# A change to a kernel

A Trainium2 kernel in raw Bass. Each change is traced through the code before it is run; then its result is given, and at the end why.

## The inputs

From the reference program:

~~~python
kernel_name = 'mk_pixart_seq_d1_seqx_r2_222b25'
~~~

The reference program's inputs, by name, type and shape:

~~~text
x: float32 [16, 256, 512]
cond_1024: float32 [16, 512]
ctx_1024: float32 [16, 256, 512]
L0_xcond_ln1_w: float32 [1024, 512]
L0_xcond_ln1_b: float32 [1024]
L0_xcond_ln2_w: float32 [1024, 512]
L0_xcond_ln2_b: float32 [1024]
L0_xcond_ln3_w: float32 [1024, 512]
L0_xcond_ln3_b: float32 [1024]
L0_xcond_qkv_w: float32 [1536, 512]
L0_xcond_sa_out_w: float32 [512, 512]
L0_xcond_q_w: float32 [512, 512]
L0_xcond_k_w: float32 [512, 512]
L0_xcond_v_w: float32 [512, 512]
L0_xcond_ca_out_w: float32 [512, 512]
L0_xcond_ffn_w1: float32 [2048, 512]
L0_xcond_ffn_b1: float32 [2048]
L0_xcond_ffn_w2: float32 [512, 2048]
L0_xcond_ffn_b2: float32 [512]
~~~

## The kernel

This version passes the check below. Parts that the changes do not touch are left out, as marked.

~~~python
from contextlib import ExitStack
import concourse.bass as bass
import numpy as np
from concourse import mybir
F32 = mybir.dt.float32
F32R = mybir.dt.float32r
ACT = mybir.ActivationFunctionType
ALU = mybir.AluOpType
AX = mybir.AxisListType
P = 128
EPS = 1e-5
ROPE_BASE = 10000.0
class Queue:
    def __init__(self, sem):
        self.sem, self.count, self.items = sem, 0, []
    def put(self, make, *tickets, signal=True):
        self.items.append((tickets, make, self.sem if signal else None, 1))
        self.count += 1 if signal else 0
        return (self.sem, self.count) if signal else None
    def dma(self, make, slot, *tickets):
        slot.count += 16
        self.items.append((tickets, make, slot.sem, 16))
        return (slot.sem, slot.count)
    def wait(self, *tickets):
        self.items.append((tickets, None, None, 0))
    def play(self, eng):
        reached = {}
        for tickets, make, sem, step in self.items:
# ... lines 29 to 32 left out
            if make is not None:
                ins = make(eng)
                if sem is not None:
                    ins.then_inc(sem, step)
# ... lines 37 to 39 left out
class Pace:
    def __init__(self):
        self.now, self.waiting = 0.0, []
    def later(self, delay, step):
        self.waiting.append((self.now + delay, len(self.waiting), step))
        self.waiting.sort(key=lambda w: w[0])
    def spend(self, us):
        end = self.now + us
        while self.waiting and self.waiting[0][0] <= end:
            due, _, step = self.waiting.pop(0)
            self.now = max(self.now, due)
            step()
        self.now = end
    def flush(self):
        while self.waiting:
            self.spend(max(0.0, self.waiting[0][0] - self.now))
def block_kernel(nc, x, condT, ctxT, lnT, lnb, attnT, w1T, b1, w2T, b2, cos, sin, pick, ident_in, x1, x2, out):
    B, L, D = x.shape
    HALF = cos.shape[1]
    HD = 2 * HALF
    H = D // HD
    F = b1.shape[1] * P
    KC = D // P
    T = L // P
    HG = H // 2
    FC = F // P
    SCALE = float(HD) ** -0.5
    ROWS = 3 * HD
    MROWS = ROWS + 2 * HG
    VW = HD + 1
    OH = 4
    N_ITEMS = 2 * B
    with ExitStack() as whole:
# ... lines 73 to 76 left out
        ident = keep("ident", [P, P])
        gb = keep("gb", [P, 3, 2 * KC, B])
        neg_half = keep("neg_half", [P, 4])
        w_hi, w_lo = (keep(f"w_{part}", [P, 4 * KC, D], F32R) for part in ("hi", "lo"))
        pe, act, dve, pool, sp = (Queue(sem(n)) for n in ("pe_done", "act_done", "dve_done", "pool_done", "sp_done"))
        slots = {}
        pace = Pace()
        def slot(name):
            if name not in slots:
                slots[name] = Slot(sem(name))
            return slots[name]
        def run(queues):
            with nc.Block() as block:
                @block.tensor
                def _(eng):
                    pe.play(eng)
                @block.scalar
                def _(eng):
                    act.play(eng)
                @block.vector
                def _(eng):
                    dve.play(eng)
                @block.gpsimd
                def _(eng):
                    pool.play(eng)
                @block.sync
                def _(eng):
                    sp.play(eng)
# ... lines 105 to 115 stand in the diff
            pick_sb = sb("pick_sb", [P, HG])
            sin_sb = sb("sin_sb", [P, T, 2, HALF])
            xn = sb("xn", [P, T, D])
            res = sb("res", [P, T, D])
            stats = sb("stats", [P, T, 6])
            mv = sb("mv", [P, T, 2])
            rstd_in = sb("rstd_in", [P, T])
            rstd = sb("rstd", [P, T])
            xT = sb("xT", [P, KC, L])
            x_hi = sb("x_hi", [P, KC, L], F32R)
            x_lo = sb("x_lo", [P, KC, L], F32R)
            ctx_hi = sb("ctx_hi", [P, KC, L], F32R)
# ... lines 128 to 138 stand in the diff
            maxT = sb("maxT", [2 * HG, L], F32R)
            NP = 3
            prob = sb("prob", [P, NP, T, L])
            rden = sb("rden", [P, OH, T])
            o_sb = sb("o_sb", [P, T, D])
            o_hi = sb("o_hi", [P, KC, L], F32R)
            o_lo = sb("o_lo", [P, KC, L], F32R)
# ... lines 146 to 150 left out
            NB = 3
            ps_g = psum("ps_g", NB)
            GEMM = 3 * KC * 0.216
            SETTLE = 0.6
            loaded_small = {
# ... lines 156 to 162 left out
            last = {}
            bank_reader = [None] * NB
            bank_turn = [0]
            def take_bank():
                n = bank_turn[0] % NB
                bank_turn[0] += 1
                free = bank_reader[n]
                assert free != "taken"
                bank_reader[n] = "taken"
                return n, free
            x_loaded, res_loaded, stored = {}, {}, {}
            def load_x(i):
                layer, b = divmod(i, B)
                src = x if layer == 0 else x1
                x_loaded[i] = sp.dma(lambda e: e.dma_start(xn[:, :, :], src[b].rearrange("(t p) d -> p t d", p=P)),
                                     slot("x_in"), last.get("xn_read"), stored.get((layer - 1, b)))
            def load_res(i):
                layer, b = divmod(i, B)
                src = x if layer == 0 else x1
                res_loaded[i] = sp.dma(lambda e: e.dma_start(res[:, :, :], src[b].rearrange("(t p) d -> p t d", p=P)),
                                       slot("res_in"), stored.get(divmod(i - 1, B)), stored.get((layer - 1, b)))
            gb_ready = {}
            def modulation(n):
                s = {}
                def chunk(c):
# ... lines 188 to 202 stand in the diff
                            ln_b[:, n, :].unsqueeze(2).broadcast_to([P, 2 * KC, B]), ALU.add), done, loaded_small["lnb"])
                        bank_reader[bank] = added
                        gb_ready[n] = dve.put(lambda e: e.tensor_scalar(
# ... lines 206 to 217 stand in the diff
                    hi = act.put(lambda e: e.activation(w_hi[:, row, :], w_raw[:, r, :], ACT.Copy), got, row_free[row])
                    lo = dve.put(lambda e: e.tensor_tensor(
                        w_lo[:, row, :], w_raw[:, r, :], w_hi[:, row, :].bitcast(F32), ALU.subtract), hi)
                    raw_free[r] = lo
                    row_ready[name] = lo
                return split
# ... lines 224 to 230 stand in the diff
                        split()
                        loading[0] -= 1
                        load_rows()
                    pace.later(2.5, finish)
            def load_weight(layer, m):
                n = MATS.index(m)
                rows_to_load.extend(((layer, m, c), n * KC + c, attnT[layer, n, c * P:(c + 1) * P, :], lambda raw: raw)
                                    for c in range(KC))
                load_rows()
# ... lines 240 to 251 stand in the diff
                    seen = dve.put(lambda e, t=t: e.bn_stats(stats[:, t, :], xn[:, t, :]), x_loaded[i])
                for t in range(T):
                    agg = dve.put(lambda e, t=t: e.bn_aggr(mv[:, t, :], stats[:, t, :]), seen)
                shifted = dve.put(lambda e: e.tensor_scalar(rstd_in[:, :], mv[:, :, 1], EPS, None, ALU.add), agg)
                root = pool.put(lambda e: e.tensor_tensor(rstd[:, :], rstd_in[:, :], neg_half[:, 0:T], ALU.pow), shifted)
                def scale():
                    for t in range(T):
                        last["xn"] = dve.put(lambda e, t=t: e.tensor_scalar(
                            xn[:, t, :], xn[:, t, :], mv[:, t, 0:1], rstd[:, t:t + 1], ALU.subtract, ALU.mult), root)
                pace.later(2.5, scale)
            def turn_x(i, half):
                layer, b = divmod(i, B)
                n, free = take_bank()
                for c in range(2):
                    for t in range(T):
                        k = 2 * half + c
                        done = pe.put(lambda e, c=c, t=t, k=k: e.transpose(
                            ps_g[:, n, c * L + t * P:c * L + (t + 1) * P], xn[:, t, k * P:(k + 1) * P], ident[:, :]),
                            last["xn"], loaded_small["ident"], free)
                last["xn_read"] = done
                if half == 1 and i + 1 < N_ITEMS:
                    load_x(i + 1)
                for c in range(2):
                    k = 2 * half + c
                    full = act.put(lambda e, c=c, k=k: e.activation(
                        xT[:, k, :], ps_g[:, n, c * L:(c + 1) * L], ACT.Identity,
                        bias=gb[:, layer, KC + k, b:b + 1], scale=gb[:, layer, k, b:b + 1]),
                        done, gb_ready[layer], last.get("xT"))
                bank_reader[n] = full
# ... lines 281 to 292 stand in the diff
                full = sp.dma(lambda e: e.dma_start(xT[:, :, :], ctxT[b].rearrange("(c p) l -> p c l", p=P)), slot("ctx_in"),
                              last["xT"])
                pieces = [slice(2 * half, 2 * half + 2) for half in range(2)]
                def split():
# ... lines 297 to 309 stand in the diff
                    if c == 0:
                        s["bank"] = take_bank()
                    n, free = s["bank"]
                    for j, (a, w) in enumerate(((hi, w_hi), (hi, w_lo), (lo, w_hi))):
# ... lines 314 to 392 stand in the diff
                hi, lo = (ctx_hi, ctx_lo) if layer else (x_hi, x_lo)
# ... lines 394 to 403 stand in the diff
            out_reader = [None]
            max_ready = {}
            o_ready, maxes_read, mixed = {}, {}, {}
            def scores(G, j):
                n = j % 2
                ring = G % NG
                for t in range(T):
                    done = pe.put(lambda e, t=t: e.matmul(
                        ps_s[:, n, t * L:(t + 1) * L], qT[0:ROWS, ring, j, t * P:(t + 1) * P], kT[0:ROWS, ring, j, :],
# ... lines 413 to 416 left out
                if j == HG - 1:
                    found = score_reader[n]
                    parts = max_parts
                    def halve():
                        hi = dve.put(lambda e: e.tensor_copy(parts[:, :, 0, :].bitcast(F32R), neg_max[G % 2][:, :, :]),
                                     found, last.get("max_parts"))
                        maxes_read[G] = dve.put(lambda e: e.tensor_tensor(
                            parts[:, :, 1, :], neg_max[G % 2][:, :, :], parts[:, :, 0, :], ALU.subtract), hi)
                    pace.later(0.0, halve)
                    pace.later(1.6, lambda: spread_max(G))
            def spread_max(G):
                n, free = take_bank()
                for t in range(T):
                    done = pe.put(lambda e, t=t: e.transpose(
                        ps_g[0:2 * HG, n, t * P:(t + 1) * P], max_parts[:, t, :, :].rearrange("p s h -> p (s h)"), ident[:, :]),
                        maxes_read[G], free, signal=t == T - 1)
# ... lines 433 to 439 stand in the diff
                n, p = j % 2, (G * HG + j) % NP
                ring = G % NG
                for t in range(T):
# ... lines 443 to 450 stand in the diff
                return probT_reader[n]
            def mix(G, j, weighed):
                i, g = divmod(G, 2)
                h = g * HG + j
                p = (G * HG + j) % NP
# ... lines 456 to 467 left out
                if o == OH - 1:
                    got = ps_o[:, 0, 0:OH * T * VW].rearrange("p (h t w) -> p h t w", t=T, w=VW)
# ... lines 470 to 476 left out
            o_split_ready = {}
            def turn_o(i, half):
                assert mixed[i] == H
                n, free = take_bank()
                for c in range(2):
                    k = 2 * half + c
                    for t in range(T):
                        done = pe.put(lambda e, c=c, t=t, k=k: e.transpose(
                            ps_g[:, n, c * L + t * P:c * L + (t + 1) * P], o_sb[:, t, k * P:(k + 1) * P], ident[:, :]),
                            o_ready[i], free, signal=(c, t) == (1, T - 1))
                last["o_read"] = done
# ... lines 488 to 494 stand in the diff
                def after(n, done):
                    added = dve.put(lambda e: e.tensor_tensor(res[:, t, :], ps_g[:, n, :], res[:, t, :], ALU.add),
                                    done, res_loaded[i])
                    bank_reader[n] = added
                    last["o_split"] = done
                    if t == T - 1:
# ... lines 501 to 585 stand in the diff
            def head(n):
                return divmod(n, HG)
            def fill_some(fill, state, goal):
                while fill and state[0] + fill[0][0] / 2 <= goal and (len(fill[0]) < 3 or fill[0][2]()):
                    cost, step = fill.pop(0)[:2]
                    step()
                    pace.spend(cost)
                    state[0] += cost
            for G in range(2 * N_ITEMS):
                i, g = divmod(G, 2)
                fill = list(second_step(i) if g else first_step(i))
                total = sum(f[0] for f in fill)
# ... lines 598 to 614 stand in the diff
            for k in range(N_HEADS_ALL - HG - LAG, N_HEADS_ALL + 1):
                if k < N_HEADS_ALL:
                    weighed[k] = weigh(*head(k))
# ... lines 618 to 626 stand in the diff
            for t in range(T):
                for cost, step, _ in out_proj(N_ITEMS - 1, t):
                    step()
                    pace.spend(cost)
            pace.flush()
            run(queues)
        with ExitStack() as stage:
            def sb(name, shape, dt=F32):
                return stage.enter_context(nc.sbuf_tensor(name, shape, dt))
            U = 4 * P
            UT = U // P
# ... lines 638 to 647 stand in the diff
            b2_sb = sb("b2_sb", [P, D])
            xn = sb("f_xn", [P, UT, D])
            res = sb("f_res", [P, UT, D])
            stats = sb("f_stats", [P, UT, 6])
            mv = sb("f_mv", [P, UT, 2])
# ... lines 653 to 655 left out
            xT = sb("f_xT", [P, U])
            x_hi = [sb(f"f_x_hi{i}", [P, KC, U], F32R) for i in range(2)]
            x_lo = [sb(f"f_x_lo{i}", [P, KC, U], F32R) for i in range(2)]
# ... lines 659 to 665 left out
            sp_b = [sp.dma(lambda e: e.dma_start(b1_sb[:, :], b1), slot("b1_in")),
                    sp.dma(lambda e: e.dma_start(b2_sb[:, :], b2.partition_broadcast(P)), slot("b2_in"))]
            half_set = dve.put(lambda e: e.memset(half_sb[:, :], -0.5))
            state = {"xn_read": None, "xT_read": None, "bank": [None, None], "turn": 0, "sent": ()}
            x_loaded, res_loaded = {}, {}
            def load(u, dst, name, *free):
                per = U // L
                return [sp.dma(lambda e, j=j: e.dma_start(
# ... lines 674 to 690 stand in the diff
                hi = act.put(lambda e: e.activation(w_h, raw[r][:, :], ACT.Copy), raw_loaded[k])
                w_ready[list(place)[k]] = f_raw_free[r] = dve.put(
# ... lines 693 to 699 stand in the diff
            def norm_unit(u):
                for t in range(UT):
                    dve.put(lambda e, t=t: e.bn_stats(stats[:, t, :], xn[:, t, :]), *x_loaded[u])
                s = (dve.sem, dve.count)
                for t in range(UT):
                    a = dve.put(lambda e, t=t: e.bn_aggr(mv[:, t, :], stats[:, t, :]), s)
                shifted = dve.put(lambda e: e.tensor_scalar(rstd_in[:, :], mv[:, :, 1], EPS, None, ALU.add), a)
# ... lines 707 to 738 left out
            def up(u, c):
# ... lines 740 to 753 left out
                hi = act.put(lambda e: e.activation(h_hi[r][:, :], h_sb[f][:, :], ACT.Copy), g, h_reader[r])
                lo = dve.put(lambda e: e.tensor_tensor(h_lo[r][:, :], h_sb[f][:, :], h_hi[r][:, :].bitcast(F32), ALU.subtract),
# ... lines 756 to 759 left out
            def down(u, c):
                r, ready = h_ready[u, c]
# ... lines 762 to 772 left out
                if c == FC - 1:
                    per = U // L
                    state["sent"] = [sp.dma(lambda e, j=j: e.dma_start(
                        out[u * per + j].rearrange("(t p) d -> p t d", p=P), res[:, j * T:(j + 1) * T, :]),
                        slot(f"f_x_out{j}"), y_reader[(j + 1) * T - 1]) for j in range(per)]
                    if u + 1 < NU:
                        residual(u + 1)
                    else:
                        sp.wait(*state["sent"])
            norm_unit(0)
            residual(0)
# ... lines 784 to 791 stand in the diff
                if n < len(chunks):
# ... lines 793 to 800 stand in the diff
                        if FC - KC - 1 <= c < FC - 1:
                            turn_unit(u + 1, c - (FC - KC - 1))
                        if c == FC - 1 and u + 2 < NU:
                            x_loaded[u + 2] = load(u + 2, xn, "f_x_in", state["xn_read"])
                if n >= LAG:
                    down(*chunks[n - LAG])
            run(queues)
def rope_tables(length, half):
    inv_freq = (1.0 / np.float32(ROPE_BASE) ** (np.arange(half, dtype=np.float32) / np.float32(half))).astype(np.float32)
    ang = np.arange(length, dtype=np.float32)[:, None] * inv_freq[None, :]
    cos = np.cos(ang).astype(np.float32)
    sin = np.sin(ang).astype(np.float32)
    return cos, np.ascontiguousarray(np.stack([-sin, sin], 1))
def kernel(x, cond_1024, ctx_1024, L0_xcond_ln1_w, L0_xcond_ln1_b, L0_xcond_ln2_w, L0_xcond_ln2_b,
# ... lines 815 to 819 left out
    B, L, D = a["x"].shape
    half = 16
    cos, sin = rope_tables(L, half)
# ... lines 823 to 846 left out
    x1, x2 = (nc.dram_tensor(n, (B, L, D), F32, kind="Internal").ap() for n in ("x_after_self", "x_after_cross"))
# ... lines 848 to 851 left out
~~~

## The check

Each version is built for the chip and then run in the instruction-level simulator with its race detector on. The run must end, and the outputs must be finite and agree with the reference within bounds. A version can fail by a data race, a semaphore race, a deadlock, NaN or inf, wrong values, a read of memory that it has not written, or a refusal by the build. The simulator fills memory that was never written with NaN and refuses most reads of bytes that still belong to an earlier tile.

## Change 1, to the kernel above

~~~diff
--- before.py
+++ after.py
@@ -105,11 +105,19 @@
             for q in queues:
                 q.items = []
         queues = (pe, act, dve, pool, sp)
+        EARLY = 3 * KC
+        def hidden_row(k):
+            c = k // 2
+            if k % 2 == 0:
+                return (w1T[:, c * P:(c + 1) * P].rearrange("(k p) f -> p k f", p=P),
+                        lambda raw: raw.rearrange("p (k f) -> p k f", k=KC))
+            return w2T[c * P:(c + 1) * P, :], lambda raw: raw
         with ExitStack() as stage:
             def sb(name, shape, dt=F32):
                 return stage.enter_context(nc.sbuf_tensor(name, shape, dt))
             MATS = ("q", "k", "v", "o")
-            w_raw = sb("w_raw", [P, 2, D])
+            NW = 4
+            w_raw = sb("w_raw", [P, NW, D])
             ln_b = sb("ln_b", [P, 3, 2 * KC])
             cond_sb = sb("cond_sb", [P, KC, B])
             cos_sb = sb("cos_sb", [P, T, HALF])
@@ -128,11 +136,12 @@
             ctx_lo = sb("ctx_lo", [P, KC, L], F32R)
             rope_c = [sb(f"rope_c{i}", [P, D]) for i in range(2)]
             rope_s = sb("rope_s", [P, D])
-            stack = {m: sb(f"stack_{m}", [P, T, H, 3, HD], F32R) for m in "qk"}
+            rot_hi, rot_lo = ({m: sb(f"{m}_{part}", [P, KC, L], F32R) for m in "qk"} for part in ("hi", "lo"))
+            CH = P // HD
             NG = 3
             qT = sb("qT", [MROWS, NG, HG, L], F32R)
             kT = sb("kT", [MROWS, NG, HG, L], F32R)
-            NV = 2
+            NV = 3
             v_sb = [sb(f"v_sb{i}", [P, T, H, VW]) for i in range(NV)]
             neg_max = [sb(f"neg_max{i}", [P, T, HG]) for i in range(2)]
             max_parts = sb("max_parts", [P, T, 2, HG])
@@ -188,15 +197,16 @@
                     if c == 0:
                         s["bank"] = take_bank()
                     bank, free = s["bank"]
-                    got = sp.dma(lambda e: e.dma_start(w_raw[:, :, :].rearrange("p a d -> p (a d)"), lnT[n, c * P:(c + 1) * P, :]),
-                                 slot("w_raw_in0"), *raw_free)
+                    r = 2 * (c % (NW // 2))
+                    got = sp.dma(lambda e: e.dma_start(w_raw[:, r:r + 2, :].rearrange("p a d -> p (a d)"), lnT[n, c * P:(c + 1) * P, :]),
+                                 slot(f"w_raw_in{r}"), *raw_free[r:r + 2])
                     for m in range(2 * KC):
-                        row = w_raw[:, m // KC, (m % KC) * P:(m % KC + 1) * P]
+                        row = w_raw[:, r + m // KC, (m % KC) * P:(m % KC + 1) * P]
                         done = pe.put(lambda e, m=m, row=row: e.matmul(
                             ps_g[:, bank, m * B:(m + 1) * B], row, cond_sb[:, c, :], start=c == 0 and m == 0,
                             stop=c == KC - 1, skip_group_check=True),
                             got, loaded_small["cond"], free, signal=m == 2 * KC - 1)
-                    raw_free[:] = [done, done]
+                    raw_free[r:r + 2] = [done, done]
                     if c == KC - 1:
                         added = dve.put(lambda e: e.tensor_tensor(
                             gb[:, n, :, :], ps_g[:, bank, 0:2 * KC * B].rearrange("p (m b) -> p m b", b=B),
@@ -206,12 +216,12 @@
                             gb[:, n, 0:KC, :], gb[:, n, 0:KC, :], 1.0, None, ALU.add), added)
                 for c in range(KC):
                     yield 1.0, lambda c=c: chunk(c)
-            raw_free = [None, None]
+            raw_free = [None] * NW
             raw_turn = [0]
             row_free = [None] * (4 * KC)
             row_ready = {}
-            def load_row(name, row, src, view, tell=None):
-                r = raw_turn[0] % 2
+            def load_row(name, row, src, view):
+                r = raw_turn[0] % NW
                 raw_turn[0] += 1
                 got = sp.dma(lambda e: e.dma_start(view(w_raw[:, r, :]), src), slot(f"w_raw_in{r}"), raw_free[r])
                 def split():
@@ -224,7 +234,7 @@
             rows_to_load = []
             loading = [0]
             def load_rows():
-                while rows_to_load and loading[0] < 2:
+                while rows_to_load and loading[0] < NW:
                     split = load_row(*rows_to_load.pop(0))
                     loading[0] += 1
                     def finish(split=split):
@@ -240,12 +250,13 @@
             ones = [dve.put(lambda e, i=i: e.memset(v_sb[i][:, :, :, HD:VW], 1.0)) for i in range(NV)]
             dve.put(lambda e: e.memset(neg_half[:, :], -0.5))
             group_ready = {}
-            group_done = {}
+            weighed_last = {}
             v_ready, v_done = {}, {}
             x_ready, ctx_ready = {}, {}
-            staged = {}
+            stacked = {}
+            rot_free = {"q": (), "k": ()}
+            stacking = []
             rope_turn = [0]
-            spread_count = {}
             rope_free = [None, None]
             def norm(i):
                 for t in range(T):
@@ -281,12 +292,13 @@
                 ks = slice(2 * half, 2 * half + 2)
                 hi = act.put(lambda e: e.activation(x_hi[:, ks, :], xT[:, ks, :], ACT.Copy), full, last.get("x_split"))
                 def low():
-                    x_ready[i] = dve.put(lambda e: e.tensor_tensor(
+                    done = dve.put(lambda e: e.tensor_tensor(
                         x_lo[:, ks, :], xT[:, ks, :], x_hi[:, ks, :].bitcast(F32), ALU.subtract), hi)
+                    x_ready[i, half] = done
+                    if layer == 0:
+                        ctx_ready[i, half] = done
                     if half == 1:
-                        last["xT"] = x_ready[i]
-                        if layer == 0:
-                            ctx_ready[i] = x_ready[i]
+                        last["xT"] = done
                 pace.later(1.5, low)
             def split_ctx(i):
                 b = i % B
@@ -297,13 +309,13 @@
                     his = [act.put(lambda e, ks=ks: e.activation(ctx_hi[:, ks, :], xT[:, ks, :], ACT.Copy), full, last.get("ctx_split"))
                            for ks in pieces]
                     def low():
-                        for ks, hi in zip(pieces, his):
-                            ctx_ready[i] = dve.put(lambda e, ks=ks: e.tensor_tensor(
+                        for half, (ks, hi) in enumerate(zip(pieces, his)):
+                            ctx_ready[i, half] = dve.put(lambda e, ks=ks: e.tensor_tensor(
                                 ctx_lo[:, ks, :], xT[:, ks, :], ctx_hi[:, ks, :].bitcast(F32), ALU.subtract), hi)
-                        last["xT"] = ctx_ready[i]
+                        last["xT"] = ctx_ready[i, 1]
                     pace.later(1.0, low)
                 pace.later(2.5, split)
-            def project(layer, m, t, hi, lo, ready, after, free_to_end=lambda: True):
+            def project(layer, m, t, hi, lo, ready, after):
                 row = MATS.index(m) * KC
                 s = {}
                 def chunk(c):
@@ -314,79 +326,83 @@
                         done = pe.put(lambda e, a=a, w=w, j=j: e.matmul(
                             ps_g[:, n, :], a[:, c, t * P:(t + 1) * P], w[:, row + c, :],
                             start=c == 0 and j == 0, stop=c == KC - 1 and j == 2),
-                            ready(), row_ready[layer, m, c], free, signal=j == 2)
+                            ready(c // 2), row_ready[layer, m, c], free, signal=j == 2)
                     row_free[row + c] = done
                     if c == KC - 1:
                         after(n, done)
                 for c in range(KC):
-                    yield GEMM / KC, lambda c=c: chunk(c), lambda c=c: (layer, m, c) in row_ready and (c < KC - 1 or free_to_end())
-            def rope_and_stack(i, m, t, n, done):
+                    yield GEMM / KC, lambda c=c: chunk(c), lambda c=c: (layer, m, c) in row_ready
+            def rope_and_turn(i, m, t, n, done):
                 r = rope_turn[0] % 2
                 rope_turn[0] += 1
-                c_out, s_out = rope_c[r], rope_s
-                by_half = ps_g[:, n, :].rearrange("p (h s d) -> p h s d", s=2, d=HALF)
-                whole_head = c_out[:, :].rearrange("p (h d) -> p h d", d=HD)
-                st = stack[m][:, t, :, :, :]
-                two = slice(0, 2) if m == "q" else slice(0, 3, 2)
-                one = 2 if m == "q" else 1
+                turned_out = rope_c[r]
+                free_out = rope_free[r]
+                assert free_out != "taken"
+                rope_free[r] = "taken"
+                dve.put(lambda e: e.tensor_tensor(
+                    turned_out[:, :].rearrange("p (h d) -> p h d", d=HALF), ps_g[:, n, :].rearrange("p (h d) -> p h d", d=HALF),
+                    cos_sb[:, t, :].unsqueeze(1).broadcast_to([P, 2 * H, HALF]), ALU.mult),
+                    done, free_out, loaded_small["cos"])
+                rotated = dve.put(lambda e: e.tensor_tensor(
+                    rope_s[:, :].rearrange("p (h s d) -> p h s d", s=2, d=HALF),
+                    ps_g[:, n, :].rearrange("p (h s d) -> p h s d", s=2, d=HALF)[:, :, ::-1, :],
+                    sin_sb[:, t, :, :].unsqueeze(1).broadcast_to([P, H, 2, HALF]), ALU.mult),
+                    last.get("rope_s"), loaded_small["sin"])
+                bank_reader[n] = rotated
+                total = pool.put(lambda e: e.tensor_tensor(turned_out[:, :], turned_out[:, :], rope_s[:, :], ALU.add), rotated)
+                last["rope_s"] = total
                 def turn():
-                    dve.put(lambda e: e.tensor_tensor(
-                        c_out[:, :].rearrange("p (h d) -> p h d", d=HALF), ps_g[:, n, :].rearrange("p (h d) -> p h d", d=HALF),
-                        cos_sb[:, t, :].unsqueeze(1).broadcast_to([P, 2 * H, HALF]), ALU.mult),
-                        done, rope_free[r], loaded_small["cos"])
-                    turned = dve.put(lambda e: e.tensor_tensor(
-                        s_out[:, :].rearrange("p (h s d) -> p h s d", s=2, d=HALF), by_half[:, :, ::-1, :],
-                        sin_sb[:, t, :, :].unsqueeze(1).broadcast_to([P, H, 2, HALF]), ALU.mult),
-                        last.get("rope_s"), loaded_small["sin"])
-                    bank_reader[n] = turned
-                    total = pool.put(lambda e: e.tensor_tensor(c_out[:, :], c_out[:, :], s_out[:, :], ALU.add), turned)
-                    last["rope_s"] = total
-                    def high():
-                        if i and spread_count.get((i - 1, m), 0) < 2 * T * (HG // 4):
-                            pace.later(0.5, high)
-                            return
-                        hi = act.put(lambda e: e.activation(
-                            st[:, :, two, :], whole_head.unsqueeze(2).broadcast_to([P, H, 2, HD]), ACT.Copy),
-                            total, last.get(f"stack_{m}"))
-                        def low():
-                            staged[i, m, t] = rope_free[r] = dve.put(lambda e: e.tensor_tensor(
-                                st[:, :, one, :], whole_head, st[:, :, 0, :].bitcast(F32), ALU.subtract),
-                                hi, last.get(f"stack_{m}"))
-                        pace.later(1.4, low)
-                    pace.later(3.0, high)
-                turn()
-            def spread(i, m, g, t, quad):
-                n, free = take_bank()
-                G = 2 * i + g
+                    if i and stacked.get((i - 1, m), 0) < 2:
+                        pace.later(0.5, turn)
+                        return
+                    b, free = take_bank()
+                    for c in range(KC):
+                        done = pe.put(lambda e, c=c: e.transpose(
+                            ps_g[:, b, c * P:(c + 1) * P], turned_out[:, c * P:(c + 1) * P], ident[:, :]),
+                            total, free, signal=c == KC - 1)
+                    rope_free[r] = done
+                    got = ps_g[:, b, :].rearrange("p (c l) -> p c l", l=P)
+                    mine = slice(t * P, (t + 1) * P)
+                    hi = act.put(lambda e: e.activation(rot_hi[m][:, :, mine], got, ACT.Copy), done, *rot_free[m])
+                    lo = bank_reader[b] = dve.put(lambda e: e.tensor_tensor(
+                        rot_lo[m][:, :, mine], got, rot_hi[m][:, :, mine].bitcast(F32), ALU.subtract), hi, *rot_free[m])
+                    if t == T - 1:
+                        for g in range(2):
+                            stack_set(2 * i + g, m, lo)
+                pace.later(2.8, turn)
+            def stack_set(G, m, ready):
                 dst = qT if m == "q" else kT
-                for j in range(4):
-                    h = g * HG + quad * 4 + j
-                    done = pe.put(lambda e, j=j, h=h: e.transpose(
-                        ps_g[0:ROWS, n, j * P:(j + 1) * P],
-                        stack[m][:, t, h, :, :].rearrange("p s d -> p (s d)").bitcast(F32), ident[:, :]),
-                        staged[i, m, t], free, signal=j == 3)
-                last[f"stack_{m}"] = done
-                spread_count[i, m] = spread_count.get((i, m), 0) + 1
-                copied = act.put(lambda e: e.activation(
-                    dst[0:ROWS, G % NG, quad * 4:quad * 4 + 4, t * P:(t + 1) * P],
-                    ps_g[0:ROWS, n, :].rearrange("p (h l) -> p h l", l=P), ACT.Copy),
-                    done, group_done[G - NG] if G >= NG else None)
-                bank_reader[n] = copied
-                group_ready.setdefault(G, []).append(copied)
-            def spreads(i, g):
-                for m in "kq":
-                    for t in range(T):
-                        for quad in range(HG // 4):
-                            yield (0.25, lambda m=m, t=t, quad=quad: spread(i, m, g, t, quad),
-                                   lambda: 2 * i + g < NG or 2 * i + g - NG in group_done)
+                parts = (rot_hi, rot_hi, rot_lo) if m == "q" else (rot_hi, rot_lo, rot_hi)
+                chunks = slice((G % 2) * HG // CH, (G % 2 + 1) * HG // CH)
+                left = [3 * CH]
+                def start(j, s):
+                    copied = sp.dma(lambda e: e.dma_start(
+                        dst[s * HD:(s + 1) * HD, G % NG, j::CH, :].bitcast(F32),
+                        parts[s][m][j * HD:(j + 1) * HD, chunks, :].bitcast(F32)),
+                        slot(f"stack_{m}{G % 2}"), ready, weighed_last.get(before(G, j)))
+                    left[0] -= 1
+                    if not left[0]:
+                        group_ready.setdefault(G, []).append(copied)
+                        rot_free[m] = (*rot_free[m], copied) if G % 2 else (copied,)
+                        stacked[G // 2, m] = stacked.get((G // 2, m), 0) + 1
+                for j in range(CH):
+                    for s in range(3):
+                        stacking.append((G, j, lambda j=j, s=s: start(j, s)))
+            def before(G, j):
+                return (G - NG) * HG + j + HG - CH
+            def stack_some(n):
+                stacking.sort(key=lambda entry: entry[:2])
+                while n and stacking and (stacking[0][0] < NG or before(*stacking[0][:2]) in weighed_last):
+                    stacking.pop(0)[2]()
+                    n -= 1
             def qk(i, m, t):
                 layer = i // B
                 if m == "k" and layer:
-                    hi, lo, ready = ctx_hi, ctx_lo, lambda: ctx_ready[i]
+                    hi, lo, ready = ctx_hi, ctx_lo, lambda half: ctx_ready[i, half]
                 else:
-                    hi, lo, ready = x_hi, x_lo, lambda: x_ready[i]
+                    hi, lo, ready = x_hi, x_lo, lambda half: x_ready[i, half]
                 def after(n, done):
-                    rope_and_stack(i, m, t, n, done)
+                    rope_and_turn(i, m, t, n, done)
                 return project(layer, m, t, hi, lo, ready, after)
             def v(i, t):
                 layer = i // B
@@ -394,10 +410,10 @@
                 def after(n, done):
                     v_ready[i] = act.put(lambda e: e.activation(
                         v_sb[i % NV][:, t, :, 0:HD], ps_g[:, n, :].rearrange("p (h d) -> p h d", d=HD), ACT.Copy),
-                        done, v_done.get(i - NV))
+                        done, v_done[i - NV] if i >= NV else None)
                     bank_reader[n] = v_ready[i]
                     last["x_split"] = last["ctx_split"] = done
-                return project(layer, "v", t, hi, lo, lambda: ctx_ready[i], after, lambda: mixed.get(i - NV, H) == H)
+                return project(layer, "v", t, hi, lo, lambda half: ctx_ready[i, half], after)
             score_reader = [None, None]
             probT_reader = [None, None]
             prob_reader = [None] * NP
@@ -433,7 +449,7 @@
                 last["max_parts"] = done
                 copied = act.put(lambda e: e.activation(maxT[:, :], ps_g[0:2 * HG, n, 0:L], ACT.Copy), done, last.get("maxT"))
                 bank_reader[n] = copied
-                last["maxT"] = max_ready[G] = sp.dma(lambda e: e.dma_start(
+                last["maxT"] = max_ready[G] = act.dma(lambda e: e.dma_start(
                     qT[ROWS:MROWS, G % NG, :, :].bitcast(F32),
                     maxT[:, :].bitcast(F32).unsqueeze(1).broadcast_to([2 * HG, HG, L])), slot("max_in"), copied)
             def weigh(G, j):
@@ -443,8 +459,7 @@
                     done = pe.put(lambda e, t=t: e.matmul(
                         ps_t[:, n, t * L:(t + 1) * L], kT[:, ring, j, t * P:(t + 1) * P], qT[:, ring, j, :],
                         start=True, stop=True), max_ready[G], *ones, probT_reader[n], signal=t == T - 1)
-                if j == HG - 1:
-                    group_done[G] = done
+                weighed_last[G * HG + j] = done
                 probT_reader[n] = act.put(lambda e: e.activation(
                     prob[:, p, :, :].rearrange("p t l -> p (t l)"), ps_t[:, n, :], ACT.Exp, scale=SCALE),
                     done, prob_reader[p])
@@ -488,7 +503,7 @@
                 ks = slice(2 * half, 2 * half + 2)
                 got = ps_g[:, n, :].rearrange("p (c l) -> p c l", l=L)
                 hi = act.put(lambda e: e.activation(o_hi[:, ks, :], got, ACT.Copy), done, last.get("o_split"))
-                o_split_ready[i] = bank_reader[n] = dve.put(lambda e: e.tensor_tensor(
+                o_split_ready[i, half] = bank_reader[n] = dve.put(lambda e: e.tensor_tensor(
                     o_lo[:, ks, :], got, o_hi[:, ks, :].bitcast(F32), ALU.subtract), hi)
             def out_proj(i, t):
                 layer, b = divmod(i, B)
@@ -501,85 +516,77 @@
                         dst = x1 if layer == 0 else x2
                         stored[layer, b] = sp.dma(lambda e: e.dma_start(
                             dst[b].rearrange("(t p) d -> p t d", p=P), res[:, :, :]), slot("x_out"), added)
-                return project(layer, "o", t, o_hi, o_lo, lambda: o_split_ready[i], after)
+                return project(layer, "o", t, o_hi, o_lo, lambda half: o_split_ready[i, half], after)
             def first_step(i):
-                nxt = i + 1 < N_ITEMS
-                if nxt:
-                    yield from qk(i + 1, "k", 0)
-                    yield from qk(i + 1, "k", 1)
-                yield from spreads(i, 1)
-                if nxt:
-                    yield from qk(i + 1, "q", 0)
-                if i >= 2:
-                    yield from out_proj(i - 2, 1)
-                if i == 0:
-                    yield from modulation(1)
-                if i == 1:
-                    yield from modulation(2)
-                if i == B - 2:
-                    yield 0.0, lambda: load_weight(1, "k")
-                if i == B + 1:
-                    yield 0.0, lambda: load_weight(1, "o")
-            def second_step(i):
-                if i + 1 < N_ITEMS:
-                    yield from qk(i + 1, "q", 1)
-                if i >= 1:
-                    yield 0.0, lambda: load_res(i - 1)
                 if i + 2 < N_ITEMS:
                     yield 0.0, lambda: norm(i + 2)
                 if i + 1 < N_ITEMS:
                     yield from v(i + 1, 0)
+                    for m in "kq":
+                        for t in range(T):
+                            yield from qk(i + 1, m, t)
+                if i == B - 2:
+                    yield 0.0, lambda: (load_weight(1, "k"), load_weight(1, "q"))
+            def second_step(i):
+                if i + 1 < N_ITEMS:
                     yield from v(i + 1, 1)
+                if i == B - 2:
+                    yield 0.0, lambda: load_weight(1, "v")
+                if i == N_ITEMS - 2:
+                    yield 0.0, first_hidden_rows
+                if i >= 1:
+                    yield 0.0, lambda: load_res(i - 1)
                 if i + 2 < N_ITEMS:
-                    yield 0.25, lambda: turn_x(i + 2, 0)
-                    yield 0.25, lambda: turn_x(i + 2, 1)
-                turns = list(spreads(i + 1, 0)) if i + 1 < N_ITEMS else []
-                yield from turns
+                    yield 0.43, lambda: turn_x(i + 2, 0)
                 if i >= 1:
-                    yield 0.25, lambda: turn_o(i - 1, 0), lambda: mixed[i - 1] == H
-                    yield 0.25, lambda: turn_o(i - 1, 1)
-                if i == B - 2:
-                    yield 0.0, lambda: load_weight(1, "q")
-                    yield 0.0, lambda: load_weight(1, "v")
+                    yield 0.43, lambda: turn_o(i - 1, 0), lambda: mixed[i - 1] == H
+                if i + 2 < N_ITEMS:
+                    yield 0.43, lambda: turn_x(i + 2, 1)
+                if i >= 1:
+                    yield 0.43, lambda: turn_o(i - 1, 1)
                 if i + 2 < N_ITEMS and i + 2 >= B:
                     yield 0.0, lambda: split_ctx(i + 2)
                 if i >= 1:
-                    yield from out_proj(i - 1, 0)
-                if i == N_ITEMS - 2:
-                    yield from tail_rows()
-            def tail_rows():
-                return ()
+                    for t in range(T):
+                        yield from out_proj(i - 1, t)
+                if i == B:
+                    yield 0.0, lambda: load_weight(1, "o")
+                if i < 2:
+                    yield from modulation(i + 1)
+            def first_hidden_rows():
+                for k in range(EARLY):
+                    rows_to_load.append((("ffn", k), k, *hidden_row(k)))
+                load_rows()
+            def drive(steps):
+                for cost, step, *ready in steps:
+                    while ready and not ready[0]():
+                        pace.spend(0.2)
+                    step()
+                    pace.spend(cost)
             load_x(0)
             norm(0)
             for _, step in modulation(0):
                 step()
             for m in ("k", "q", "v", "o"):
                 load_weight(0, m)
-            pace.flush()
             for r in range(NG):
                 ones.append(dve.put(lambda e, r=r: e.tensor_copy(
                     kT[ROWS:MROWS, r, :, :], pick_sb[ROWS:MROWS, :].unsqueeze(2).broadcast_to([2 * HG, HG, L])),
                     loaded_small["pick"]))
+            pace.spend(3.0)
             for half in range(2):
                 turn_x(0, half)
-            pace.flush()
+            pace.spend(2.5)
             norm(1)
             for m in "kq":
                 for t in range(T):
-                    for cost, step, _ in qk(0, m, t):
-                        pace.spend(cost)
-                        step()
+                    drive(qk(0, m, t))
             for t in range(T):
-                for cost, step, _ in v(0, t):
-                    pace.spend(cost)
-                    step()
-            pace.flush()
+                drive(v(0, t))
             for half in range(2):
                 turn_x(1, half)
-            for cost, step, _ in spreads(0, 0):
-                pace.spend(cost)
-                step()
-            pace.flush()
+            pace.spend(4.0)
+            stack_some(2 * 2 * 3 * CH)
             LAG = 3
             N_HEADS_ALL = N_ITEMS * H
             weighed = {}
@@ -598,17 +605,22 @@
                 state = [0.0]
                 for j in range(HG):
                     n = G * HG + j
+                    if j == 0:
+                        assert len(group_ready[G]) == 2
                     scores(G, j)
                     pace.spend(0.21)
+                    stack_some(2)
                     fill_some(fill, state, total * (3 * j + 1) / (3 * HG))
                     if n - HG - LAG >= 0:
                         weighed[n - HG - LAG] = weigh(*head(n - HG - LAG))
                         pace.spend(0.21)
+                    stack_some(1)
                     fill_some(fill, state, total * (3 * j + 2) / (3 * HG))
                     if n - HG - LAG - 1 >= 0:
                         k = n - HG - LAG - 1
                         mix(*head(k), weighed.pop(k))
-                        pace.spend(0.42)
+                        pace.spend(0.86)
+                    stack_some(1)
                     fill_some(fill, state, total * (3 * j + 3) / (3 * HG) + (1.0 if j == HG - 1 else 0.0))
                 assert not fill
             pace.flush()
@@ -618,9 +630,7 @@
                     pace.spend(0.21)
                 if k - 1 >= N_HEADS_ALL - HG - LAG - 1:
                     mix(*head(k - 1), weighed.pop(k - 1))
-                    pace.spend(0.42)
-            for _, step, _ in out_proj(N_ITEMS - 2, 1):
-                step()
+                    pace.spend(0.86)
             load_res(N_ITEMS - 1)
             for half in range(2):
                 turn_o(N_ITEMS - 1, half)
@@ -638,10 +648,8 @@
             NU = B * L // U
             more_hi, more_lo = (sb(f"f_w_{part}", [P, 2 * FC - 4 * KC, D], F32R) for part in ("hi", "lo"))
             place = {}
-            for c in range(FC):
-                for n in (1, 2):
-                    k = len(place)
-                    place[n, c] = (w_hi[:, k, :], w_lo[:, k, :]) if k < 4 * KC else (more_hi[:, k - 4 * KC, :], more_lo[:, k - 4 * KC, :])
+            for k in range(2 * FC):
+                place[1 + k % 2, k // 2] = (w_hi[:, k, :], w_lo[:, k, :]) if k < 4 * KC else (more_hi[:, k - 4 * KC, :], more_lo[:, k - 4 * KC, :])
             NR = 4
             raw = [sb(f"f_raw{i}", [P, D]) for i in range(NR)]
             b1_sb = sb("b1_sb", [P, FC])
@@ -674,17 +682,13 @@
                     dst[:, j * T:(j + 1) * T, :], x2[u * per + j].rearrange("(t p) d -> p t d", p=P)),
                     slot(f"{name}{j}"), *free) for j in range(per)]
             x_loaded[0] = load(0, xn, "f_x_in")
-            w_ready, f_raw_free = {}, [None] * NR
+            w_ready = {(1 + k % 2, k // 2): row_ready["ffn", k] for k in range(EARLY)}
+            f_raw_free = [None] * NR
             raw_loaded = {}
             def load_row(k):
-                n, c = list(place)[k]
                 r = k % NR
-                if n == 1:
-                    src = w1T[:, c * P:(c + 1) * P].rearrange("(k p) f -> p k f", p=P)
-                    dst = raw[r][:, :].rearrange("p (k f) -> p k f", k=KC)
-                else:
-                    src, dst = w2T[c * P:(c + 1) * P, :], raw[r][:, :]
-                raw_loaded[k] = sp.dma(lambda e: e.dma_start(dst, src), slot(f"f_raw_in{r}"), f_raw_free[r])
+                src, view = hidden_row(k)
+                raw_loaded[k] = sp.dma(lambda e: e.dma_start(view(raw[r][:, :]), src), slot(f"f_raw_in{r}"), f_raw_free[r])
             def split_row(k):
                 r = k % NR
                 w_h, w_l = place[list(place)[k]]
@@ -693,7 +697,7 @@
                     lambda e: e.tensor_tensor(w_l, raw[r][:, :], w_h.bitcast(F32), ALU.subtract), hi)
                 if k + NR < len(place):
                     load_row(k + NR)
-            for k in range(NR):
+            for k in range(EARLY, EARLY + NR):
                 load_row(k)
             x_split_read = [None, None]
             x_ready, res_ready = {}, {}
@@ -784,8 +788,7 @@
             for k in range(KC):
                 turn_unit(0, k)
             x_loaded[1] = load(1, xn, "f_x_in", state["xn_read"])
-            for k in range(4):
-                split_row(k)
+            split_next = EARLY
             LAG = 1
             chunks = [(u, c) for u in range(NU) for c in range(FC)]
             for n in range(len(chunks) + LAG):
@@ -793,8 +796,9 @@
                     u, c = chunks[n]
                     up(u, c)
                     if u == 0:
-                        for k in range(2 * c + 4, min(2 * c + 6, len(place))):
-                            split_row(k)
+                        while split_next < min(EARLY + 2 * c + 2, len(place)):
+                            split_row(split_next)
+                            split_next += 1
                     if u + 1 < NU:
                         if c == FC - KC - 4:
                             norm_unit(u + 1)
~~~

### Trace

1. Hunks, in order.
- `EARLY`, `hidden_row`: source and view of FFN weight rows. `w_raw` grows from 2 to `NW = 4` rows.
- `stack` is replaced by `rot_hi`/`rot_lo`; `CH`; `NV` goes from 2 to 3.
- `modulation`: ring of two row pairs in `w_raw`, with `raw_free[r:r+2]`.
- `load_row`/`load_rows`: modulo `NW`.
- `weighed_last`, `stacked`, `rot_free`, `stacking`: new bookkeeping.
- `turn_x`, `split_ctx`, `project`: readiness per half; `free_to_end` removed.
- `rope_and_stack` and `spread` become `rope_and_turn`, `stack_set`, `stack_some`, with SBUF-to-SBUF DMAs on semaphores `stack_{m}{G%2}`.
- `v`: `v_done[i - NV]`. `spread_max`: its DMA moves from `sp` to `act`. `weigh`: a ticket per head. `turn_o`/`out_proj`: per half.
- `first_step`/`second_step`: new fill order; prologue, main loop and tail: new pacing.
- FFN: `place` renumbered, rows below `EARLY` loaded in the first stage.

2. Sizes. `half = 16` gives HD = 32. Transposes place two chunks of L columns in a bank of 512 floats, and `ks = slice(2 * half, 2 * half + 2)` over two halves covers KC = 4. So L = 256, D = 512, T = 2, H = 16, HG = 8, CH = 4, ROWS = 96, MROWS = 112.
SBUF per partition: `w_raw` +4096, one more `v_sb` +2·16·33·4 = 4224, `rot_*` +4·4·256·4 = 16384, `stack` −2·(2·16·96·4) = −24576. The net is +128 bytes.

3. Do the stacking DMAs place the right heads? For G%2 = 0, `chunks` is 0:2; destination `j::CH` is heads j and j+4; source partitions are j·32 onward. Head j+4c lies in chunk c at position j. Both sides are [32, 2, 256]. Query parts are hi, hi, lo and key parts are hi, lo, hi, as in the removed slices. Correct.

4. Can the overwritten ring slot still be read? `before(3, 0)` = 4, the weigh of head 4 of group 0, which follows head 0's on PE. The scores of those heads are earlier on PE, and the Trainium skill (TensorE page) states that matmuls start and complete in program order. For G < 3, `before` is at most −1 and `get` returns None. Ordered.

5. Can increments of group G+2 meet group G's wait on `stack_{m}{G%2}`? G+2's DMAs wait for `ready`, a DVE write of `rot_lo` that waits on `rot_free[m]`, which holds the last count of both groups of the previous item. The guard `stacked.get((i - 1, m), 0) < 2` ensures that those tickets exist. Twelve DMAs, 192 increments, all needed. Closed.

6. `act.dma` for `maxT`: ACT is a legal HWDGE issuer, and the DMA waits for `copied`. The next writer of `maxT` waits for `last["maxT"]`. Closed. `v_done[i - NV]`: v(i+1,0) is issued at n ≥ 16i and needs item i−2, whose last head is 16i−17; mixes have reached 16i−13. Closed.

7. `x_hi` reuse: v(i+1,1) now follows k and q of item i+1 and sets `last["x_split"]` before `turn_x(i + 2, 0)`. PE order covers the k and q reads. Closed.

8. `xT` reuse. `split_ctx` writes all of `xT` by DMA: `full = sp.dma(lambda e: e.dma_start(xT[:, :, :], ...), slot("ctx_in"), last["xT"])`. The ticket is read when `split_ctx` is called. Within `turn_x`, `last["xT"] = done` is set only inside `low`, when half == 1, after `pace.later(1.5, low)`. Question: does 1.5 of pace pass between `turn_x(i + 2, 1)` and `split_ctx(i + 2)`?

9. Before the change, after `turn_x(i+2, 1)` came its own 0.25, eight spreads of 0.25 (m × t × quad), and two `turn_o` of 0.25: 2.75 in all. After the change only `turn_x` 0.43 and `turn_o(i - 1, 1)` 0.43 precede `split_ctx`, plus any pace spent between fills.

10. Run second_step(i) at a middle i with i+2 ≥ B, no modulation. Costs: v 4·0.648 = 2.592, four turns 1.72, out_proj 5.184; total 9.496, or 0.3957 per goal unit of 24. `turn_x 0` needs 2.807 ≤ goal, so m = 8 (3.165). Then `turn_o 0` waits for `mixed[i - 1] == H`. With n = 16i+8+j the mix handles head 16i−4+j, so the last head of item i−1, 16i−1, is mixed at j = 3, just before the third fill, m = 12, goal 4.748.

11. That one call to `fill_some` pops: `turn_o 0` (3.022 → 3.452), `turn_x 1` (3.667 ≤ 4.748, → 3.882), `turn_o 1` (4.097, → 4.312), `split_ctx` (4.312 ≤ 4.748). Pace from `turn_x 1` to `split_ctx` is 0.86. `low` falls due at 1.5, so it has not run. Even without the `mixed` gate, `turn_x 1` at m = 10 and `split_ctx` at m = 11 lie 0.43 + 0.21 + 0.43 = 1.07 apart. At i = B−2 with modulation added, the larger goal still admits all four in one call.

12. So `last["xT"]` is the ticket of the previous item's last split, already met. Is the DMA held back otherwise? On `sp`, the preceding `load_x(i + 3)` waits for `last["xn_read"]`, the PE transposes of half 1. That is the very ticket that also releases the ACT write `xT[:, k, :]` of half 1. Nothing makes `sp` wait for that ACT write, the ACT copy into `x_hi` reading `xT`, or the DVE subtraction reading `xT` into `x_lo`. `low` later emits that subtraction with a wait on `hi` only. The context DMA and these accesses touch the same bytes unordered.

13. Could `xT` be protected by the reader side? `split` and its `low` wait on `full`, but only for ctx. The ACT write of `xT` waits on `done`, `gb_ready` and the stale `last["xT"]`; not on the DMA. No closing line exists.

14. Remaining places. `rot_hi` is written per t after `rot_free`; closed by step 5. Prologue `stack_some(48)` covers 2·2·12 entries for groups 0 and 1, so the length assertion on `group_ready` holds for groups 0 and 1. FFN `k = 2c + (n − 1)` matches `hidden_row`. For early rows, `w_hi` row k < 12 holds the q, k, v weights of layer 1, last read by item N_ITEMS−1's projections; `first_hidden_rows` comes after v(i+1,1) at i = N_ITEMS−2 and `row_free` carries those reads. Closed.

15. Ranking: the `xT` overwrite is fixed in the emitted program at the first layer-1 item and at each later one, with no ordering path. The detector should report the DMA write against ACT or DVE before values are compared. Forecast: a data race on `xT`.

Verdict before the run: it fails with a data race (chance of passing: 5 in 100).

### Result

The version failed with a data race.

~~~text
RaceCondition: Single-core race (core 0)
WRITE(xT) without proper synchronization with prior op WRITE(xT) which is Activation instruction #534, but this WRITE is only synchronized with Activation instructions through #527. The current op is SDMA packets on HWDGE queue of SP (qSPDynamicHW) engines 0,1,2,3,4,5,6,7,8,9,10,11,12,13,14,15 (#828 on engine 0).
Prior Instruction I-11117 : ACT Activation wait:S[pe_done]>=1441 out=[dt.float32@xT_set+512:[[1024, 128], [1, 256]]] in=[dt.float32@ps_g_set+1024:[[1536, 128], [1, 256]], dt.float32@gb_set+224:[[384, 128], [1, 1]], dt.float32@gb_set+160:[[384, 128], [1, 1]], 0] func=ActivationFunctionType.Identity  update:S[act_done]++1
Current Instruction I-17528 :  SP DMACopy out=[dt.float32@xT_set:[[1024, 128], [256, 4], [1, 256]]] in=[dt.float32@in_ctxT_set:[[256, 128], [32768, 4], [1, 256]]] queue=qSPDynamicHW mode=Copy oob_is_err=True cce_op=AluOpType.bypass single_packet=False ant_dge_precooked=True  update:S[ctx_in]+=16
~~~

## Trying a fix

Steps 8 to 12 found this fault. Activation #534 is the half-1 write of `xT` (offset 512, `k` = 2); its gb offsets 224 and 160 fit item 16. SDMA #828 is `split_ctx`'s context load, whose stale `last["xT"]` ticket covers Activation only through #527.

~~~diff
--- before.py
+++ after.py
@@ -546,5 +546,5 @@
                     yield 0.43, lambda: turn_o(i - 1, 1)
                 if i + 2 < N_ITEMS and i + 2 >= B:
-                    yield 0.0, lambda: split_ctx(i + 2)
+                    yield 0.0, lambda: split_ctx(i + 2), lambda: (i + 2, 1) in x_ready
                 if i >= 1:
                     for t in range(T):
~~~

The gate holds `split_ctx` until `low` has set `x_ready[i + 2, 1]` and `last["xT"]`; that DVE ticket follows the ACT writes, both ACT copies and both subtractions. In step 11's schedule the load moves from m = 12 to m = 15, and over 3.5 of pace remain for the context split, so `assert not fill` and `ctx_ready` should hold. `split_ctx` takes no bank. The main risk is a second fault after item 16 that the first one hid. Chance of passing: 85 in 100.

The patched version passed the check.

The pass bears out the cause; the patched version was not run on a chip. The patch cures the fault and adds the order that reusing `xT` needs; it gives up the earlier place of the context load among SP's DMAs. The cause's "covers Activation only through #527" is wrong: that number bounds all that orders the DMA, SP's preceding waits included, not the ticket alone. `turn_x` still reads `last["xn"]` with only pace behind it.

## Why change 1 failed

A wait orders only the work that its ticket names and what was ordered before that work, and `last["xT"]` is looked up when `split_ctx` is called, so it must already hold the ticket of the item just turned. This comes from the code, and the message agrees: no wait orders the pair. Before the change emission order alone protected these lines: at least 2.75 of pace before the lookup, against a delay of 1.5. The Trainium skill's overview calls unsynchronised access to the same memory a real hazard, so a chip is exposed too (not run).

The trace in hindsight. The forecast before the first run was right, and steps 8 to 12 decided it. The recount holds: total 9.496, goal 4.748 at m = 12, gap 0.86, or 1.07 without the `mixed` gate. One aside in step 11 is false: "At i = B−2 with modulation added". The `gb` row of 384 is 3·8·16, so B = 16, and modulation is yielded only for i < 2, not at i = 14. Step 1's "`place` renumbered" is false too: both forms give row k to `(1 + k % 2, k // 2)`; nothing rests on it. The result confirms L = 256 and names an ACT write as the partner; the DVE pair is not named. Step 10 leans on left-out lines of `mix` for when `mixed` reaches H, but the 1.07 case covers that. The patched version passed, so no second fault that this check can see was hidden behind the race.

To carry over. When a change shortens or reorders emission in a generator that delays steps, check for each ticket looked up at emission time that the delayed step which stores it has already run; guard it by readiness, not by pace.
